# A change to a kernel

A Trainium2 kernel in Tile for eight cores. Each change is traced through the code before it is run; then its result is given, and at the end why.

## The inputs

From the reference program:

~~~python
kernel_name = 'mk_decoder_preln_d1_seqx_r8_758483'
~~~

The reference program's inputs, by name, type and shape, before any split over the cores:

~~~text
x: bfloat16 [16, 56, 128]
ctx_768: bfloat16 [16, 1500, 96]
L0_attn_W_qkv: bfloat16 [128, 384]
L0_attn_b_qkv: bfloat16 [384]
L0_attn_W_out: bfloat16 [128, 128]
L0_attn_b_out: bfloat16 [128]
L0_xattn_Wq: bfloat16 [128, 1024]
L0_xattn_Wkv: bfloat16 [96, 2048]
L0_xattn_Wproj: bfloat16 [1024, 128]
L0_xattn_bproj: bfloat16 [128]
L0_ffn_gate_w: bfloat16 [8, 128]
L0_ffn_ln_gamma: bfloat16 [128]
L0_ffn_ln_beta: bfloat16 [128]
L0_ffn_fc1s: bfloat16 [8, 512, 128]
L0_ffn_b1s: bfloat16 [8, 512]
L0_ffn_fc2s: bfloat16 [8, 128, 512]
L0_ffn_b2s: bfloat16 [8, 128]
~~~

## The kernel

This version passes the check below.

~~~python
import numpy as np
import ml_dtypes
import concourse.bass as bass
from concourse import mybir
F32 = mybir.dt.float32
BF = mybir.dt.bfloat16
FH = mybir.dt.float16
ALU = mybir.AluOpType
ACTF = mybir.ActivationFunctionType
AX = mybir.AxisListType
ENG = mybir.EngineType
EPS = 1e-5
ALL = [list(range(8))]
TIE = 2.0 ** -37
LO, HI = 1e-25, 1e18
def input_shard_spec():
    m = ("core_a", "core_b", "hbm")
    return {
        "x": (m, None, None),
        "ctx_768": (m, None, None),
        "L0_xattn_Wq": (None, m),
        "L0_xattn_Wproj": (m, None),
        "L0_ffn_fc1s": (m, None, None),
        "L0_ffn_fc2s": (m, None, None),
        "L0_ffn_b1s": (m, None),
    }
def _consts():
    p = np.arange(128)
    c = np.zeros((128, 16), np.float32)
    for j in range(4):
        c[:, j] = ((p // 8) % 4 == j)
    c[:, 4] = p < 127
    c[:, 5] = p == 127
    c[:, 6] = p % 64 < 56
    q = p % 64
    for e in range(8):
        c[:, 8 + e] = ((q < 24) & (q % 8 == e)) * 1.0 - ((q >= 32) & (q < 56) & ((q - 32) % 8 == e)) + ((q >= 56) & (q < 60))
    t = np.arange(896)
    idx = np.stack([-(t // 128) * 128 * TIE, -(t % 128) * TIE]).astype(ml_dtypes.bfloat16)
    own = np.zeros((8, 128, 128), np.float32)
    for r in range(8):
        i = 112 * r + np.where(p < 64, np.minimum(p, 55), 56 + np.minimum(p - 64, 55))
        for h in (0, 64):
            own[r, h:h + 24], own[r, h + 56:h + 58] = 1, 1
            own[r, h + 58], own[r, h + 59] = (i // 128) * 128 * TIE, (i % 128) * TIE
    own = own.astype(ml_dtypes.bfloat16)
    eo = np.zeros((128, 2, 56), np.float16)
    for b in range(2):
        for s in range(56):
            eo[64 * b + s, s % 2, 28 * b + s // 2] = 1
    return c, idx, own, eo
def kernel(tc, ins, outs):
    nc = tc.nc
    V, S, G, T, SY = nc.vector, nc.scalar, nc.gpsimd, nc.tensor, nc.sync
    out = outs[0]
    ins = {k: v[tuple(slice(None) for _ in v.shape)] for k, v in ins.items()}
    cnp, inp, onp, enp = _consts()
    ctab = nc.inline_tensor(cnp, name="ctab")
    itab = nc.inline_tensor(inp, name="itab")
    otab = nc.inline_tensor(onp, name="otab")
    etab = nc.inline_tensor(enp.reshape(128, 112), name="etab")
    with tc.sbuf_pool(name="sb", bufs=1) as sb, tc.psum_pool(name="ps", bufs=1) as ps, \
            tc.manual_schedule(engines={ENG.PE, ENG.DVE, ENG.Activation, ENG.SP, ENG.Pool}):
        def t(shape, dt, name, tag=None, bufs=None):
            return sb.tile(shape, dt, name=name, tag=tag or name, bufs=bufs or 1)
        def psS(name, shape=(128, 2, 512), dt=F32):
            return ps.tile(list(shape), dt, name=name, tag="S", bufs=2)
        def psO(i, name, shape=(128, 512), dt=F32):
            return ps.tile(list(shape), dt, name=name, tag=f"O{i}", bufs=1)
        def psM(shape, dt, name):
            return ps.tile(shape, dt, name=name, tag="M", bufs=2)
        def gather(dst, src):
            with tc.collective(replica_groups=ALL, shared_outs=[dst], sems=1) as cc:
                (rv,) = cc.sems
                cc.remote_dma_broadcast_einops(dst, src, remote_sem=rv, repeat="R p f -> S p R f")
                cc.wait_inc(rv, 16, acquire=[dst])
        xs = t([128, 128], BF, "xs")
        xflat = ins["x"].rearrange("b s d -> (b s) d")
        V.memset(xs[96:128, :], 0.0)
        wz = t([128, 512], BF, "wz")
        V.memset(wz[:], 0.0)
        def warm(dst, n, cols=512):
            for _ in range(n):
                T.matmul(dst[:, 0:cols], lhsT=wz[:, 0:128], rhs=wz[:, 0:cols], start=True, stop=True)
        SY.dma_start(xs[0:64, :], xflat[0:64])
        S.dma_start(xs[64:120, :], xflat[56:112])
        cst = t([128, 16], F32, "cst")
        SY.dma_start(cst[:], ctab[:, :])
        wqkv = t([128, 384], BF, "wqkv")
        S.dma_start(wqkv[:], ins["L0_attn_W_qkv"][:, :])
        wq2 = t([128, 128], BF, "wq2")
        SY.dma_start(wq2[:], ins["L0_xattn_Wq"][:, :])
        wp2 = t([128, 128], BF, "wp2")
        SY.dma_start(wp2[:], ins["L0_xattn_Wproj"][:, :])
        S.preload_act_table(ACTF.Exp)
        ident = t([128, 128], BF, "ident")
        V.memset(ident[:], 1.0)
        rows = t([3, 128], BF, "rows")
        rowp = t([1, 256], BF, "rowp")
        G.affine_select(out=ident[:], in_=ident[:], pattern=[[-1, 128]], compare_op=ALU.is_equal, fill=0.0, base=0, channel_multiplier=1)
        G.dma_start(rows[:], ins["L0_attn_b_qkv"].rearrange("(a b) -> a b", a=3))
        y1 = [t([125, 12, 97], BF, f"y{b}") for b in range(2)]
        G.memset(y1[0][:, :, 96:97], 1.0)
        G.memset(y1[1][:, :, 96:97], 1.0)
        P1 = t([128, 904], BF, "P1")
        G.memset(P1[:, 896:904], 1.0)
        pid = G.partition_id()
        identf = t([128, 128], F32, "identf")
        G.tensor_copy(identf[:], ident[:])
        identh = t([128, 128], FH, "identh")
        mhalf = t([128, 1], F32, "mhalf")
        V.memset(mhalf[:], -0.5)
        onesf = t([128, 128], BF, "onesf")
        G.memset(onesf[:], 1.0)
        ones1 = t([1, 128], BF, "ones1")
        V.memset(ones1[:], 1.0)
        v9 = t([128, 16, 9], FH, "v9")
        V.memset(v9[:], 0.0)
        V.memset(v9[0:56, :, 8:9], 1.0)
        V.memset(v9[64:120, :, 8:9], 1.0)
        oT = t([96, 16, 2, 64], FH, "oT")
        V.memset(oT[:, :, :, 56:64], 0.0)
        V.tensor_copy(identh[:], ident[:])
        wout = t([128, 128], BF, "wout")
        ysrc = [ins["ctx_768"][b].rearrange("(p t) c -> p t c", t=12) for b in range(2)]
        SY.dma_start(y1[0][0:112, :, 0:96], ysrc[0][0:112])
        SY.dma_start(y1[0][112:125, :, 0:96], ysrc[0][112:125])
        SY.dma_start(wout[:], ins["L0_attn_W_out"][:, :])
        f1 = t([128, 4, 128], BF, "f1")
        SY.dma_start(f1[:], ins["L0_ffn_fc1s"][0].rearrange("(c p) d -> p c d", p=128))
        f2 = t([128, 512], BF, "f2")
        SY.dma_start(f2[:], ins["L0_ffn_fc2s"][0])
        g8 = t([8, 128], BF, "g8")
        SY.dma_start(g8[:], ins["L0_ffn_gate_w"][:, :])
        rows2 = t([2, 128], BF, "rows2")
        SY.dma_start(rows2[0:1, :], ins["L0_ffn_ln_gamma"].unsqueeze(0))
        SY.dma_start(rows2[1:2, :], ins["L0_ffn_ln_beta"].unsqueeze(0))
        SY.dma_start(y1[1][0:112, :, 0:96], ysrc[1][0:112])
        SY.dma_start(y1[1][112:125, :, 0:96], ysrc[1][112:125])
        b1r = t([128, 512], BF, "b1r")
        SY.dma_start(b1r[:], ins["L0_ffn_b1s"][0].partition_broadcast(128))
        wk2 = t([96, 128], BF, "wk2")
        wv2 = t([96, 128], BF, "wv2")
        G.dma_start(wk2[:], ins["L0_xattn_Wkv"][:, bass.ds(pid * 128, 128)])
        def norm(src, tag, mid=None):
            st = t([128, 6], F32, tag + "st")
            mv = t([128, 2], F32, tag + "mv")
            ve = t([128, 1], F32, tag + "ve")
            rs = t([128, 1], F32, tag + "rs")
            V.bn_stats(st[:], src)
            V.bn_aggr(mv[:], st[:])
            V.tensor_scalar(ve[:], mv[:, 1:2], EPS, None, op0=ALU.add)
            G.tensor_tensor(rs[:], ve[:], mhalf[:], ALU.pow)
            if mid is not None:
                mid()
            xn = t([128, 128], FH, tag + "xn")
            V.tensor_scalar(xn[:], src, mv[:, 0:1], rs[:], op0=ALU.subtract, op1=ALU.mult)
            return xn
        xn = norm(xs[:], "l1")
        G.dma_start(wv2[:], ins["L0_xattn_Wkv"][:, bass.ds(pid * 128 + 1024, 128)])
        G.dma_start(rowp[:, 0:128], ins["L0_attn_b_out"].unsqueeze(0))
        G.dma_start(rowp[:, 128:256], ins["L0_xattn_bproj"].unsqueeze(0))
        w0 = psS("w0")[:, 0, :]
        warm(w0, 8)
        warm(w0, 1, 256)
        pr = psS("pr", (128, 3), BF)
        T.transpose(pr[:], rows[:], ident[0:3, 0:3])
        cols = t([128, 5], F32, "cols")
        S.copy(cols[:, 0:3], pr[:])
        cq = t([128, 1], F32, "cq")
        S.activation(cq[:], cols[:, 0:1], ACTF.Copy, scale=cst[:, 3:4])
        pt = psM([128, 128], FH, "pt1")
        T.transpose(pt[:], xn[:], identh[:])
        xnT = t([128, 128], FH, "xnT")
        V.tensor_copy(xnT[:], pt[:])
        warm(w0, 1, 256)
        pq_ = psM([128, 128], F32, "pq_")
        T.matmul(pq_[:], lhsT=wqkv[:, 0:128], rhs=xnT[:], start=True, stop=True)
        pk_ = psO(0, "pk_", (128, 128))
        T.matmul(pk_[:], lhsT=wqkv[:, 128:256], rhs=xnT[:], start=True, stop=True)
        pq2 = psO(1, "pq2", (128, 128))
        T.matmul(pq2[:], lhsT=wqkv[:, 0:128], rhs=xnT[:], start=True, stop=True)
        pv = psM([128, 128], F32, "pv")
        T.matmul(pv[:], lhsT=xnT[:], rhs=wqkv[:, 256:384], start=True, stop=True)
        qm = t([128, 3, 128], FH, "qm")
        qm3 = t([128, 128], FH, "qm3")
        kT = t([128, 128], FH, "kT")
        V.scalar_tensor_tensor(out=qm[:], in0=pq_[:].unsqueeze(1).to_broadcast([128, 3, 128]), scalar=cols[:, 0:1],
                               in1=cst[:, 0:3].unsqueeze(2).to_broadcast([128, 3, 128]), op0=ALU.add, op1=ALU.mult)
        S.activation(kT[:], pk_[:], ACTF.Identity, bias=cols[:, 1:2])
        S.activation(qm3[:], pq2[:], ACTF.Identity, scale=cst[:, 3:4], bias=cq[:])
        V.tensor_scalar(v9[:, :, 0:8], pv[:].rearrange("p (h d) -> p h d", d=8), cst[:, 6:7], None, op0=ALU.mult)
        warm(w0, 3)
        for half in range(2):
            s1 = psS(f"s1{half}")
            for g2 in range(2):
                g = half * 2 + g2
                gr = slice(32 * g, 32 * g + 32)
                for b in range(2):
                    T.matmul(s1[64 * b:64 * b + 64, g2, 0:168].rearrange("p (j q) -> p j q", j=3),
                             lhsT=kT[gr, 64 * b:64 * b + 64], rhs=qm[gr, :, 64 * b:64 * b + 56], start=True, stop=True)
                    T.matmul(s1[64 * b:64 * b + 64, g2, 168:224],
                             lhsT=kT[gr, 64 * b:64 * b + 64], rhs=qm3[gr, 64 * b:64 * b + 56], start=True, stop=True)
            S.activation(P1[:, half * 448:half * 448 + 448].rearrange("p (g c) -> p g c", g=2), s1[:, :, 0:224], ACTF.Exp)
        w1 = psO(1, "w1")
        warm(w1, 3)
        o1 = psM([128, 16, 9], F32, "o1")
        for h in range(16):
            for b in range(2):
                T.matmul(o1[64 * b:64 * b + 64, h, :], lhsT=P1[64 * b:64 * b + 64, h * 56:h * 56 + 64],
                         rhs=v9[64 * b:64 * b + 64, h, :], start=True, stop=True)
        gm = t([8, 1], F32, "gm")
        gc = t([8, 128], F32, "gc")
        gT = t([128, 8], F32, "gT")
        py0 = psS("py0", (96, 2, 8, 128), BF)
        def y0t(lo, hi):
            for k in range(lo, hi):
                T.transpose(py0[:, k // 6, k % 6, 0:125], y1[0][:, k, 0:96], ident[0:125, 0:125])
        pw = psM([128, 320], BF, "pw")
        T.transpose(pw[:, 0:128], wq2[:], ident[:])
        T.transpose(pw[:, 128:224], wk2[:], ident[0:96, 0:96])
        T.transpose(pw[:, 224:320], wv2[:], ident[0:96, 0:96])
        wT = t([128, 320], BF, "wT")
        S.copy(wT[:], pw[:])
        y0t(0, 4)
        warm(w1, 1)
        rcall = t([128, 30], F32, "rcall")
        rc1 = rcall[:, 0:16]
        V.reciprocal(rc1, o1[:, :, 8])
        on1 = t([128, 16, 8], FH, "on1")
        V.tensor_tensor(on1[:], o1[:, :, 0:8], rc1.unsqueeze(2).to_broadcast([128, 16, 8]), ALU.mult)
        pam = [psO(i, f"pam{i}") for i in range(2)]
        aw = t([128, 2, 96], FH, "aw")
        mw = t([96, 2, 128], FH, "mw")
        for i in range(2):
            r = slice(64 * i, 64 * i + 64)
            T.matmul(pam[i][:, 0:96], lhsT=wT[r, 0:128], rhs=wT[r, 128:224], start=True, stop=True)
            S.copy(aw[:, i, :], pam[i][:, 0:96])
        awa = t([128, 8, 192], FH, "awa")
        mwa = t([96, 8, 256], FH, "mwa")
        gather(awa[:], aw[:].rearrange("p a c -> p (a c)"))
        V.reduce_sum(gm[:], g8[:], axis=AX.X)
        V.tensor_scalar(gc[:], g8[:], 128.0, gm[:], op0=ALU.mult, op1=ALU.subtract)
        pa = psM([128, 128], FH, "pa")
        T.transpose(pa[:], on1[:].rearrange("p h d -> p (h d)"), identh[:])
        aT = t([128, 128], FH, "aT")
        V.tensor_scalar(aT[:], pa[:], cols[:, 2:3], float(1.0 / np.sqrt(128.0)), op0=ALU.add, op1=ALU.mult)
        y0t(4, 8)
        po = psM([128, 128], F32, "po")
        T.matmul(po[:], lhsT=ones1[:], rhs=rowp[:, 0:128], start=True, stop=False)
        T.matmul(po[:], lhsT=aT[:], rhs=wout[:], start=False, stop=True)
        x1 = t([128, 128], F32, "x1")
        V.tensor_tensor(x1[:], po[:], xs[:], ALU.add)
        y0t(8, 12)
        pgx = psM([128, 512], F32, "pgx")
        pgc = pgx[:, 0:8]
        T.transpose(pgc, gc[:], identf[0:8, 0:8])
        S.mul(gT[:], pgc, 1.0 / 128.0)
        for i in range(2):
            r = slice(64 * i, 64 * i + 64)
            T.matmul(pam[i][0:96, 128:256], lhsT=wT[r, 224:320], rhs=wp2[r, :], start=True, stop=True)
        yT = [t([97, 12, 128], BF, f"yT{b}") for b in range(2)]
        for i in range(2):
            S.copy(mw[:, i, :], pam[i][0:96, 128:256])
        S.copy(yT[0][0:96, :, 0:125].rearrange("p (a k) c -> p a k c", a=2), py0[:, :, 0:6, 0:125])
        C1 = t([128, 128], FH, "C1")
        G.affine_select(out=C1[:], in_=ident[:], pattern=[[0, 128]], compare_op=ALU.not_equal, fill=-1.0, base=-127, channel_multiplier=1)
        warm(pgx[:, 128:512], 1, 384)
        def mid():
            py = psO(0, "py10", (96, 6, 128), BF)
            for k in range(6):
                T.transpose(py[:, k, 0:125], y1[1][:, k, 0:96], ident[0:125, 0:125])
            V.tensor_copy(yT[1][0:96, 0:6, 0:125], py[:, :, 0:125])
        xn2 = norm(x1[:], "l2", mid)
        gather(mwa[:], mw[:].rearrange("p a c -> p (a c)"))
        pr2 = psM([128, 2], BF, "pr2")
        T.transpose(pr2[:], rows2[:], ident[0:2, 0:2])
        S.copy(cols[:, 3:5], pr2[:])
        LW = t([128, 128], FH, "LW")
        fT = t([128, 1024], FH, "fT")
        fraw = t([128, 512], BF, "fraw")
        fw = t([128, 8, 1024], FH, "fw")
        pf = psS("pf", (128, 2, 1024), BF)
        for c in range(4):
            T.transpose(pf[:, 0, 128 * c:128 * c + 128], f1[:, c, :], ident[:])
        for c in range(4):
            T.transpose(pf[:, 1, 128 * c:128 * c + 128], f2[:, 128 * c:128 * c + 128], ident[:])
        S.copy(fraw[:], pf[:, 0, 0:512])
        py11 = psO(1, "py11", (96, 6, 128), BF)
        for k in range(6):
            T.transpose(py11[:, k, 0:125], y1[1][:, 6 + k, 0:96], ident[0:125, 0:125])
        S.copy(yT[1][0:96, 6:12, 0:125], py11[:, :, 0:125])
        warm(pgx[:, 128:512], 1, 256)
        pt2 = psM([128, 128], FH, "pt2")
        T.transpose(pt2[:], xn2[:], identh[:])
        xn2T = t([128, 128], FH, "xn2T")
        V.tensor_copy(xn2T[:], pt2[:])
        qT = [[t([96, 448], FH, f"qT{b}{i}") for i in range(2)] for b in range(2)]
        def queries(b, i, eng):
            pq = psM([96, 448], F32, f"pq{b}{i}") if b == 0 else psO(i, f"pq{b}{i}", (96, 448))
            for k in range(8):
                h = 8 * i + k
                T.matmul(pq[:, k * 56:k * 56 + 56], lhsT=awa[:, h // 2, 96 * (h % 2):96 * (h % 2) + 96],
                         rhs=xn2T[:, 64 * b:64 * b + 56], start=True, stop=True)
            (eng.copy if eng is S else eng.tensor_copy)(qT[b][i][:], pq[:])
        queries(0, 0, V)
        queries(0, 1, S)
        V.tensor_copy(fT[:, 512:1024], pf[:, 1, 0:512])
        b2r = t([128, 1024], BF, "b2r")
        G.memset(b2r[:], 0.0)
        SY.dma_start(b2r[0:1, :], ins["L0_ffn_b2s"].rearrange("e d -> (e d)").unsqueeze(0))
        EO = t([128, 112], FH, "EO")
        SY.dma_start(EO[:], etab[:, :])
        spa = t([128, 8, 112], BF, "spa")
        G.memset(spa[:], 1.0)
        for h in (0, 64):
            SY.dma_start(spa[h + 56:h + 58].rearrange("p r f -> p (r f)"), itab[:, :])
        own = t([128, 128], BF, "own")
        G.dma_start(own[:], otab[bass.ds(pid, 1)].rearrange("r p f -> (r p) f"))
        sel = [t([128, 128], BF, f"sel{e}") for e in range(8)]
        EF = t([128, 112], F32, "EF")
        G.tensor_copy(EF[:], EO[:])
        hs = [t([128, 4, 2, 64], FH, f"hs{i}") for i in range(4)]
        for i in range(4):
            G.memset(hs[i][:, :, :, 56:64], 0.0)
        def side(i):
            if i in (0, 1):
                queries(1, i, V)
            if i == 2:
                V.tensor_scalar(LW[:], C1[:], cols[:, 3:4], None, op0=ALU.mult)
                V.tensor_copy(LW[:, 127:128], cols[:, 4:5])
            if i == 5:
                pf3 = psM([128, 512], F32, "pf3")
                T.matmul(pf3[:], lhsT=LW[:], rhs=fraw[:], start=True, stop=True)
                V.scalar_tensor_tensor(out=fT[:, 0:512], in0=b1r[:], scalar=cst[:, 5:6], in1=pf3[:], op0=ALU.mult, op1=ALU.add)
                gather(fw[:], fT[:])
        on1b = t([128, 3, 96], FH, "on1b")
        on = [t([128, 7, 96], FH, f"on{b}") for b in range(2)]
        rc = [[rcall[:, 16 + 7 * b + 4 * i:20 + 7 * b + 3 * i] for i in range(2)] for b in range(2)]
        oo = {}
        Ps = {}
        def smm(b, k):
            s2 = psS(f"s2{b}_{k}")
            for i in range(2):
                T.matmul(s2[0:125, i, 0:448], lhsT=yT[b][0:96, k, 0:125], rhs=qT[b][i][:], start=True, stop=True)
            P = t([125, 896], BF, f"P{b}_{k}", tag="P", bufs=5)
            S.activation(P[:].rearrange("p (a c) -> p a c", a=2), s2[0:125, :, 0:448], ACTF.Exp, scale=0.125)
            Ps[b, k] = P
        def pvmm(b, k):
            if k == 0:
                oo[b] = [psO(i, f"oo{b}{i}") if b == 0 else psM([128, 512], F32, f"oo{b}{i}") for i in range(2)]
            P = Ps.pop((b, k))
            for j in range(7):
                bank, col = (0, j) if j < 4 else (1, j - 4)
                T.matmul(oo[b][bank][:, col * 97:col * 97 + 97], lhsT=P[:, 128 * j:128 * j + 128], rhs=y1[b][:, k, :],
                         start=(k == 0 and j in (0, 4)), stop=(k == 11), skip_group_check=True)
        def normalize(b):
            for i, lo, n in ((0, 0, 4), (1, 4, 3)):
                o3 = oo[b][i][:, 0:97 * n].rearrange("p (j c) -> p j c", c=97)
                V.reciprocal(rc[b][i], o3[:, :, 96])
                V.tensor_tensor(on[b][:, lo:lo + n, :], o3[:, :, 0:96], rc[b][i].unsqueeze(2).to_broadcast([128, n, 96]), ALU.mult)
        pend = []
        for i in range(24):
            b, k = divmod(i, 12)
            smm(b, k)
            pend.append((b, k))
            lag = 2
            while len(pend) > lag:
                pvmm(*pend.pop(0))
                if pend[0] == (1, 0):
                    normalize(0)
            side(i)
            if i == 16:
                tc.mark_branch_hint_location("guard", hint=0, engines=[ENG.PE])
        pot0 = psO(0, "pot0", (96, 896), FH)
        for j in range(7):
            T.transpose(pot0[:, 128 * j:128 * j + 128], on[0][:, j, :], identh[:])
        V.tensor_copy(oT[:, :, 0, 0:56], pot0[:].rearrange("p (h s) -> p h s", s=56))
        for bk in pend:
            pvmm(*bk)
        w2 = psS("w2")[:, 0, :]
        warm(w2, 1)
        o3 = [oo[1][i][:, 0:97 * n].rearrange("p (j c) -> p j c", c=97) for i, n in ((0, 4), (1, 3))]
        for i in range(2):
            V.reciprocal(rc[1][i], o3[i][:, :, 96])
        for j in range(3):
            S.activation(on1b[:, j, :], o3[1][:, j, 0:96], ACTF.Copy, scale=rc[1][1][:, j:j + 1])
        V.tensor_tensor(on[1][:, 0:4, :], o3[0][:, :, 0:96], rc[1][0].unsqueeze(2).to_broadcast([128, 4, 96]), ALU.mult)
        ck = t([128, 30], F32, "ck")
        cnt = t([128, 1], F32, "cnt")
        flag = t([1, 1], mybir.dt.int32, "flag")
        V.tensor_scalar(ck[:], rcall[:], LO, HI, op0=ALU.max, op1=ALU.min)
        V.scalar_tensor_tensor(out=ck[:], in0=ck[:], scalar=1.0, in1=rcall[:], op0=ALU.mult, op1=ALU.is_equal, accum_out=cnt[:])
        pota = psO(1, "pota", (96, 512), FH)
        for j in range(4):
            T.transpose(pota[:, 128 * j:128 * j + 128], on[1][:, j, :], identh[:])
        V.tensor_copy(oT[:, 0:9, 1, 0:56], pota[:, 0:504].rearrange("p (h s) -> p h s", s=56))
        potb = psS("potb", (96, 512), FH)
        for j in range(3, 7):
            T.transpose(potb[:, 128 * j - 384:128 * j - 256], on[1][:, 3, :] if j == 3 else on1b[:, j - 4, :], identh[:])
        S.copy(oT[:, 9:16, 1, 0:56], potb[:, 120:512].rearrange("p (h s) -> p h s", s=56))
        S.preload_act_table(ACTF.Gelu_apprx_tanh)
        pfl = psM([1, 1], F32, "pfl")
        T.matmul(pfl[:], lhsT=cnt[:], rhs=mhalf[:], start=True, stop=True)
        V.tensor_scalar(flag[:], pfl[:], 1924.0, 2.0, op0=ALU.add, op1=ALU.mult)
        px = psM([128, 128], F32, "px")
        x2 = t([128, 128], F32, "x2")
        T.matmul(px[:], lhsT=ones1[:], rhs=rowp[:, 128:256], start=True, stop=False)
        for h in range(16):
            T.matmul(px[:], lhsT=oT[:, h].rearrange("p b s -> p (b s)"), rhs=mwa[:, h // 2, 128 * (h % 2):128 * (h % 2) + 128], start=False, stop=(h == 15))
        bad = nc.values_load(flag[0:1, 0:1], min_val=0, max_val=7680)
        def stable():
            for b in range(2):
                G.memset(yT[b][96:97], 1.0)
            sc = t([128, 16, 56], F32, "sc")
            mx = t([128, 16], F32, "mx")
            Pq = t([128, 16, 64], BF, "Pq")
            V.memset(Pq[:, :, 56:64], 0.0)
            for half in range(2):
                ss = psS(f"ss{half}")
                for g2 in range(2):
                    g = half * 2 + g2
                    gr = slice(32 * g, 32 * g + 32)
                    for j in range(4):
                        for b in range(2):
                            q = qm[gr, j, 64 * b:64 * b + 64] if j < 3 else qm3[gr, 64 * b:64 * b + 64]
                            T.matmul(ss[64 * b:64 * b + 64, g2, 56 * j:56 * j + 56], lhsT=q, rhs=kT[gr, 64 * b:64 * b + 56], start=True, stop=True)
                h8 = slice(8 * half, 8 * half + 8)
                for g2 in range(2):
                    h4 = slice(8 * half + 4 * g2, 8 * half + 4 * g2 + 4)
                    sv = ss[:, g2, 0:224].rearrange("p (j k) -> p j k", j=4)
                    V.tensor_reduce(mx[:, h4], sv, axis=AX.X, op=ALU.max)
                    V.tensor_tensor(sc[:, h4], sv, mx[:, h4].unsqueeze(2).to_broadcast([128, 4, 56]), ALU.subtract)
                S.activation(Pq[:, h8, 0:56], sc[:, h8], ACTF.Exp)
            vb = []
            for b in range(2):
                pvb = psO(b, f"pvb{b}")
                v_ = t([128, 16, 9], FH, f"vb{b}")
                for h2 in range(2):
                    T.matmul(pvb[64 * h2:64 * h2 + 64, 0:128], lhsT=xnT[:, 64 * b:64 * b + 64], rhs=wqkv[:, 256:384], start=True, stop=True)
                V.tensor_scalar(v_[:, :, 0:8], pvb[:, 0:128].rearrange("p (h d) -> p h d", d=8), cst[:, 6:7], None, op0=ALU.mult)
                V.tensor_copy(v_[:, :, 8:9], cst[:, 6:7].unsqueeze(1).to_broadcast([128, 16, 1]))
                vb.append(v_)
            os_ = [psO(h2, f"os{h2}") for h2 in range(2)]
            rs_ = t([128, 8, 2], F32, "rs_")
            ons = t([128, 8, 2, 8], FH, "ons")
            Pt = t([128, 128], BF, "Pt")
            Pqv = Pq[:].rearrange("p h k -> p (h k)")
            vf = t([128, 2, 18], FH, "vf")
            onr = t([128, 8, 18], F32, "onr")
            with tc.For_i(0, 8) as hp:
                pp = psS("pp", (128, 2, 1024), BF)
                T.transpose(pp[:, 0, 0:128], Pqv[:, bass.ds(hp * 128, 128)], ident[:])
                V.tensor_copy(Pt[:], pp[:, 0, 0:128])
                for b in range(2):
                    V.tensor_copy(vf[:, b, :], vb[b][:].rearrange("p h d -> p (h d)")[:, bass.ds(hp * 18, 18)])
                for h2 in range(2):
                    hr = slice(64 * h2, 64 * h2 + 64)
                    for b in range(2):
                        T.matmul(os_[h2][64 * b:64 * b + 64, 0:9], lhsT=Pt[hr, 64 * b:64 * b + 64], rhs=vf[hr, b, 9 * h2:9 * h2 + 9], start=True, stop=True)
                    V.tensor_copy(onr[:, bass.ds(hp, 1), 9 * h2:9 * h2 + 9], os_[h2][:, 0:9].unsqueeze(1))
            for h2 in range(2):
                ov_ = onr[:, :, 9 * h2:9 * h2 + 9]
                V.reciprocal(rs_[:, :, h2], ov_[:, :, 8])
                V.tensor_tensor(ons[:, :, h2, :], ov_[:, :, 0:8], rs_[:, :, h2].unsqueeze(2).to_broadcast([128, 8, 8]), ALU.mult)
            pas = psM([128, 128], FH, "pas")
            T.transpose(pas[:], ons[:].rearrange("p a h d -> p (a h d)"), identh[:])
            aTs = t([128, 128], FH, "aTs")
            V.tensor_scalar(aTs[:], pas[:], cols[:, 2:3], float(1.0 / np.sqrt(128.0)), op0=ALU.add, op1=ALU.mult)
            pos = psM([128, 128], F32, "pos")
            T.matmul(pos[:], lhsT=ones1[:], rhs=rowp[:, 0:128], start=True, stop=False)
            T.matmul(pos[:], lhsT=aTs[:], rhs=wout[:], start=False, stop=True)
            V.tensor_tensor(x1[:], pos[:], xs[:], ALU.add)
            xns = norm(x1[:], "l2s")
            pts = psM([128, 128], FH, "pts")
            T.transpose(pts[:], xns[:], identh[:])
            V.tensor_copy(xn2T[:], pts[:])
            qF = [t([97, 896], FH, f"qF{b}") for b in range(2)]
            onS = t([128, 7, 96], FH, "onS")
            rcs = t([128, 7], F32, "rcs")
            mm = t([128, 2], F32, "mm")
            nm = t([128, 1], FH, "nm")
            Pf = t([125, 896], BF, "Pf")
            with tc.For_i(0, 8) as c:
                pqs = psO(0, "pqs", (96, 2, 128))
                for i in range(2):
                    T.matmul(pqs[:, i, :], lhsT=awa[:, bass.ds(c, 1), 96 * i:96 * i + 96].rearrange("p a c -> p (a c)"), rhs=xn2T[:], start=True, stop=True)
                for b in range(2):
                    V.tensor_copy(qF[b][0:96, bass.ds(c * 112, 112)].rearrange("p (a s) -> p a s", a=2), pqs[:, :, 64 * b:64 * b + 56])
            for b in range(2):
                pm = psM([1, 896], FH, f"pm{b}")
                with tc.For_i(0, 7) as j:
                    sa = psS(f"sa{b}")
                    sb_ = psS(f"sb{b}")
                    for k3 in range(3):
                        dst = sa[:, k3, 0:500] if k3 < 2 else sb_[:, 0, 0:500]
                        T.matmul(dst.rearrange("p (a c) -> p a c", a=4), lhsT=qF[b][0:96, bass.ds(j * 128, 128)],
                                 rhs=yT[b][0:96, 4 * k3:4 * k3 + 4, 0:125], start=True, stop=True)
                    V.tensor_reduce(mm[:, 0:1], sa[:, :, 0:500], axis=AX.XY, op=ALU.max)
                    V.tensor_reduce(mm[:, 1:2], sb_[:, 0, 0:500], axis=AX.X, op=ALU.max)
                    V.tensor_scalar(nm[:], mm[:, 0:1], mm[:, 1:2], -1.0, op0=ALU.max, op1=ALU.mult)
                    T.transpose(pm[0:1, bass.ds(j * 128, 128)], nm[:], identh[:])
                V.tensor_copy(qF[b][96:97, :], pm[:])
                of = [psO(i, f"of{b}{i}") for i in range(2)]
                for i in range(2):
                    T.matmul(of[i][:, 0:388], lhsT=wz[:, 0:128], rhs=wz[:, 0:388], start=True, stop=False, skip_group_check=True)
                with tc.For_i(0, 12) as k:
                    sx = psS(f"sx{b}")
                    for i in range(2):
                        T.matmul(sx[0:125, i, 0:448], lhsT=yT[b][:, bass.ds(k, 1), 0:125].rearrange("p a c -> p (a c)"), rhs=qF[b][:, 448 * i:448 * i + 448], start=True, stop=True)
                    S.activation(Pf[:].rearrange("p (a c) -> p a c", a=2), sx[0:125, :, 0:448], ACTF.Exp, scale=0.125)
                    for j in range(7):
                        bank, col = (0, j) if j < 4 else (1, j - 4)
                        T.matmul(of[bank][:, col * 97:col * 97 + 97], lhsT=Pf[:, 128 * j:128 * j + 128], rhs=y1[b][:, bass.ds(k, 1), :].rearrange("p a c -> p (a c)"),
                                 start=False, stop=False, skip_group_check=True)
                for i, lo, n in ((0, 0, 4), (1, 4, 3)):
                    o4 = of[i][:, 0:97 * n].rearrange("p (j c) -> p j c", c=97)
                    V.reciprocal(rcs[:, lo:lo + n], o4[:, :, 96])
                    V.tensor_tensor(onS[:, lo:lo + n, :], o4[:, :, 0:96], rcs[:, lo:lo + n].unsqueeze(2).to_broadcast([128, n, 96]), ALU.mult)
                pot = psM([96, 896], FH, f"pots{b}")
                with tc.For_i(0, 7) as j:
                    T.transpose(pot[:, bass.ds(j * 128, 128)], onS[:, bass.ds(j, 1), :].rearrange("p a c -> p (a c)"), identh[:])
                V.tensor_copy(oT[:, :, b, 0:56], pot[:].rearrange("p (h s) -> p h s", s=56))
            T.matmul(px[:], lhsT=ones1[:], rhs=rowp[:, 128:256], start=True, stop=False, skip_group_check=True)
            oTv = oT[:].rearrange("p h b s -> p (h b s)")
            with tc.For_i(0, 8) as c:
                for i in range(2):
                    T.matmul(px[:], lhsT=oTv[:, bass.ds(c * 256 + 128 * i, 128)], rhs=mwa[:, bass.ds(c, 1), 128 * i:128 * i + 128].rearrange("p a c -> p (a c)"),
                             start=False, stop=False, skip_group_check=True)
            S.preload_act_table(ACTF.Gelu_apprx_tanh)
        with tc.If(bad != 0, preferred_fallthrough_block=True, label="guard"):
            stable()
        V.tensor_tensor(x2[:], px[:], x1[:], ALU.add)
        pxt = psM([128, 128], F32, "pxt")
        T.transpose(pxt[:], x2[:], identf[:])
        w4 = psS("w4")[:, 0, :]
        warm(w4, 2)
        x2T = t([128, 128], F32, "x2T")
        S.copy(x2T[:], pxt[:])
        st3 = t([128, 6], F32, "st3")
        mv3 = t([128, 2], F32, "mv3")
        V.bn_stats(st3[:], x2[:])
        V.bn_aggr(mv3[:], st3[:])
        ve3 = t([128, 2], F32, "ve3")
        V.tensor_scalar(ve3[:, 0:1], mv3[:, 1:2], EPS, None, op0=ALU.add)
        V.tensor_scalar(ve3[:, 1:2], mv3[:, 1:2], 1.0 + EPS, EPS * EPS, op0=ALU.mult, op1=ALU.add)
        rs3 = t([128, 2], F32, "rs3")
        G.tensor_tensor(rs3[:], ve3[:], mhalf[:].to_broadcast([128, 2]), ALU.pow)
        pg = psS("pg", (128, 8))
        T.matmul(pg[:], lhsT=x2T[:], rhs=gT[:], start=True, stop=True)
        oe = [psO(i, f"oe{i}") for i in range(2)]
        for i in range(2):
            T.matmul(oe[i][:], lhsT=onesf[:], rhs=b2r[:, 512 * i:512 * i + 512], start=True, stop=False, skip_group_check=True)
        v3 = t([128, 3, 8], F32, "v3")
        th = t([128, 8], F32, "th")
        S.activation(th[:], pg[:], ACTF.Tanh, scale=rs3[:, 0:1])
        z = t([128, 128], FH, "z")
        V.tensor_scalar(z[:], x2[:], mv3[:, 0:1], rs3[:, 1:2], op0=ALU.subtract, op1=ALU.mult)
        u = t([128, 128], F32, "u")
        xu = t([128, 128], F32, "xu")
        pz = psM([128, 128], FH, "pz")
        T.transpose(pz[:], z[:], identh[:])
        zT = t([128, 128], FH, "zT")
        S.activation(zT[:], pz[:], ACTF.Identity, scale=cst[:, 4:5], bias=cst[:, 5:6])
        V.tensor_scalar(v3[:, 0, :], th[:], 1.0, 0.5, op0=ALU.add, op1=ALU.mult)
        vb = v3[:].rearrange("p a e -> p (a e)").bitcast(BF).rearrange("p (n two) -> p n two", two=2)[:, :, 1]
        V.tensor_tensor(v3[:, 1, :], v3[:, 0, :], vb[:, 0:8], ALU.subtract)
        V.tensor_tensor(v3[:, 2, :], v3[:, 1, :], vb[:, 8:16], ALU.subtract)
        warm(w4, 1)
        V.tensor_scalar(u[:], x2[:], mv3[:, 0:1], rs3[:, 0:1], op0=ALU.subtract, op1=ALU.mult)
        psp = psM([128, 128], BF, "psp")
        for h in (0, 32, 96):
            T.transpose(psp[h:h + 24, :], vb, ident[:])
        warm(w4, 1)
        spT = t([24, 112], BF, "spT")
        V.tensor_copy(spT[:].rearrange("p (b s) -> p b s", b=2), psp[0:24, :].rearrange("p (b s) -> p b s", b=2)[:, :, 0:56])
        gather(spa[0:24], spT[:])
        for h in (32, 96):
            V.tensor_copy(own[h:h + 24, :], psp[h:h + 24, :])
        for e in range(4):
            V.tensor_scalar(sel[e][:], own[:], cst[:, 8 + e:9 + e], None, op0=ALU.mult)
        V.tensor_copy(spa[64:88], spa[0:24])
        V.tensor_tensor(xu[:], x2[:], u[:], ALU.add)
        Ev = t([128, 4, 112], FH, "Ev")
        for e in range(4, 8):
            G.tensor_scalar(sel[e][:], own[:], cst[:, 8 + e:9 + e], None, op0=ALU.mult)
        for e in range(4):
            G.tensor_scalar(Ev[:, e, :], EO[:], v3[:, 0, 4 + e:5 + e], None, op0=ALU.mult)
        oes = [t([128, 4, 128], FH, f"oes{i}") for i in range(2)]
        zv = zT[:].rearrange("p (b s) -> p b s", b=2)[:, :, 0:56]
        def fc1(e):
            ph = psS(f"ph{e}")[:, 0, 0:448] if e < 2 else psM([128, 448], F32, f"ph{e}")[:]
            for c in range(4):
                T.matmul(ph[:, 112 * c:112 * c + 112].rearrange("p (b s) -> p b s", b=2),
                         lhsT=fw[:, e, 128 * c:128 * c + 128], rhs=zv, start=True, stop=True)
            S.activation(hs[e % 4][:, :, :, 0:56], ph.rearrange("p (c b s) -> p c b s", b=2, s=56), ACTF.Gelu_apprx_tanh)
        def fc2(e):
            for c in range(4):
                T.matmul(oe[e // 4][:, (e % 4) * 128:(e % 4) * 128 + 128], lhsT=hs[e % 4][:, c].rearrange("p b s -> p (b s)"),
                         rhs=fw[:, e, 512 + 128 * c:640 + 128 * c], start=False, stop=(c == 3), skip_group_check=True)
        dw = [t([128, 112], FH, f"dw{e}") for e in range(8)]
        acts = (5, 7)
        rank = [t([128, 2], F32, f"rank{e}") for e in range(8)]
        dds = {}
        def dmm(e):
            if e in acts:
                dds[e] = [psM([128, 448], F32, f"dd{e}{i}") for i in range(2)]
                ap = [d[:] for d in dds[e]]
            else:
                dds[e] = psS(f"dd{e}")
                ap = [dds[e][:, i, 0:448] for i in range(2)]
            for i in range(2):
                r = slice(64 * i, 64 * i + 64)
                T.matmul(ap[i], lhsT=sel[e][r], rhs=spa[r, 4 * i:4 * i + 4, :], start=True, stop=True)
        def rk(e):
            dd = dds.pop(e)
            if e in acts:
                for i in range(2):
                    jk = t([128, 448], BF, f"jk{e}{i}", tag="jka", bufs=1)
                    S.activation(jk[:], dd[i][:], ACTF.Sign, accum_out=rank[e][:, i:i + 1])
            else:
                jk = t([128, 2, 448], BF, f"jk{e}", tag="jkv", bufs=2)
                V.tensor_scalar(jk[:], dd[:, :, 0:448], 0.0, None, op0=ALU.is_gt, op1=ALU.add, accum_out=rank[e][:, 0:1])
        def weigh(e):
            thr = 111.5
            if e in acts:
                th_ = t([128, 1], F32, f"thr{e}")
                V.tensor_scalar(th_[:], rank[e][:, 1:2], -1.0, -672.0, op0=ALU.mult, op1=ALU.add)
                thr = th_[:]
            if e < 4:
                w = t([128, 1], F32, f"w{e}")
                V.scalar_tensor_tensor(out=w[:], in0=rank[e][:, 0:1], scalar=thr, in1=v3[:, 0, e:e + 1], op0=ALU.is_lt, op1=ALU.mult)
                G.tensor_scalar(dw[e][:], EO[:], w[:], None, op0=ALU.mult)
            else:
                V.scalar_tensor_tensor(out=dw[e][:], in0=rank[e][:, 0:1].to_broadcast([128, 112]), scalar=thr,
                                       in1=Ev[:, e - 4, :], op0=ALU.is_lt, op1=ALU.mult)
        def comb(e, stop=False):
            for i in range(2):
                T.matmul(res[i][:], lhsT=dw[e][:, 56 * i:56 * i + 56], rhs=oes[e // 4][:, e % 4, :], start=False, stop=stop, skip_group_check=True)
        for e in range(4):
            fc1(e)
        fc2(0)
        dmm(0)
        rk(0)
        fc2(1)
        dmm(1)
        rk(1)
        fc1(4)
        fc2(2)
        fc1(5)
        fc2(3)
        weigh(0)
        dmm(2)
        rk(2)
        S.copy(oes[0][:], oe[0][:].rearrange("p (e d) -> p e d", e=4))
        fc1(6)
        fc2(4)
        weigh(1)
        dmm(3)
        rk(3)
        fc1(7)
        fc2(5)
        weigh(2)
        dmm(4)
        rk(4)
        fc2(6)
        dmm(5)
        rk(5)
        fc2(7)
        weigh(3)
        dmm(6)
        rk(6)
        S.copy(oes[1][:], oe[1][:].rearrange("p (e d) -> p e d", e=4))
        dmm(7)
        rk(7)
        weigh(4)
        res = [psO(i, f"res{i}", (56, 128)) for i in range(2)]
        for i in range(2):
            T.matmul(res[i][:], lhsT=EF[:, 56 * i:56 * i + 56], rhs=xu[:], start=True, stop=False, skip_group_check=True)
        for e in range(5):
            comb(e)
        weigh(5)
        comb(5)
        weigh(6)
        comb(6)
        weigh(7)
        comb(7, True)
        ro = t([56, 256], BF, "ro")
        V.tensor_copy(ro[:, 0:128], res[0][:])
        S.copy(ro[:, 128:256], res[1][:])
        every = t([56, 8, 256], BF, "every")
        gather(every[:], ro[:])
        ov = out.rearrange("(r b) s e -> r (b s e)", r=8).rearrange("r (p f) -> p r f", f=256)
        SY.dma_start(ov, every[:])
~~~

## The check

Each version is built for the chip and then run in the instruction-level simulator with its race detector on. The run must end, and the outputs must be finite and agree with the reference within bounds. A version can fail by a data race, a semaphore race, a deadlock, NaN or inf, wrong values, a read of memory that it has not written, or a refusal by the build. The simulator fills memory that was never written with NaN and refuses most reads of bytes that still belong to an earlier tile. Tile gives a tile its slot at its first write; tiles of one tag take their slots in the order in which the code first writes them, while other ready work may be reordered; a deadlock over slots is found when the kernel is built.

## Change 1, to the kernel above

~~~diff
--- before.py
+++ after.py
@@ -422,15 +422,13 @@
                     g = half * 2 + g2
                     gr = slice(32 * g, 32 * g + 32)
                     for j in range(4):
-                        for b in range(2):
-                            q = qm[gr, j, 64 * b:64 * b + 64] if j < 3 else qm3[gr, 64 * b:64 * b + 64]
-                            T.matmul(ss[64 * b:64 * b + 64, g2, 56 * j:56 * j + 56], lhsT=q, rhs=kT[gr, 64 * b:64 * b + 56], start=True, stop=True)
+                        T.matmul(ss[:, g2, 128 * j:128 * j + 128], lhsT=qm[gr, j, :] if j < 3 else qm3[gr, :], rhs=kT[gr, :], start=True, stop=True)
                 h8 = slice(8 * half, 8 * half + 8)
-                for g2 in range(2):
-                    h4 = slice(8 * half + 4 * g2, 8 * half + 4 * g2 + 4)
-                    sv = ss[:, g2, 0:224].rearrange("p (j k) -> p j k", j=4)
-                    V.tensor_reduce(mx[:, h4], sv, axis=AX.X, op=ALU.max)
-                    V.tensor_tensor(sc[:, h4], sv, mx[:, h4].unsqueeze(2).to_broadcast([128, 4, 56]), ALU.subtract)
+                for b in range(2):
+                    tr = slice(64 * b, 64 * b + 64)
+                    sv = ss[tr].rearrange("p g (j k) -> p (g j) k", j=4)[:, :, 64 * b:64 * b + 56]
+                    V.tensor_reduce(mx[tr, h8], sv, axis=AX.X, op=ALU.max)
+                    V.tensor_tensor(sc[tr, h8], sv, mx[tr, h8].unsqueeze(2).to_broadcast([64, 8, 56]), ALU.subtract)
                 S.activation(Pq[:, h8, 0:56], sc[:, h8], ACTF.Exp)
             vb = []
             for b in range(2):
@@ -480,16 +478,16 @@
             rcs = t([128, 7], F32, "rcs")
             mm = t([128, 2], F32, "mm")
             nm = t([128, 1], FH, "nm")
-            Pf = t([125, 896], BF, "Pf")
+            Pf = [t([125, 896], BF, f"Pf{b}") for b in range(2)]
             with tc.For_i(0, 8) as c:
                 pqs = psO(0, "pqs", (96, 2, 128))
                 for i in range(2):
                     T.matmul(pqs[:, i, :], lhsT=awa[:, bass.ds(c, 1), 96 * i:96 * i + 96].rearrange("p a c -> p (a c)"), rhs=xn2T[:], start=True, stop=True)
                 for b in range(2):
                     V.tensor_copy(qF[b][0:96, bass.ds(c * 112, 112)].rearrange("p (a s) -> p a s", a=2), pqs[:, :, 64 * b:64 * b + 56])
-            for b in range(2):
-                pm = psM([1, 896], FH, f"pm{b}")
-                with tc.For_i(0, 7) as j:
+            pm = [psO(b, f"pm{b}", (1, 896), FH) for b in range(2)]
+            with tc.For_i(0, 7) as j:
+                for b in range(2):
                     sa = psS(f"sa{b}")
                     sb_ = psS(f"sb{b}")
                     for k3 in range(3):
@@ -499,28 +497,32 @@
                     V.tensor_reduce(mm[:, 0:1], sa[:, :, 0:500], axis=AX.XY, op=ALU.max)
                     V.tensor_reduce(mm[:, 1:2], sb_[:, 0, 0:500], axis=AX.X, op=ALU.max)
                     V.tensor_scalar(nm[:], mm[:, 0:1], mm[:, 1:2], -1.0, op0=ALU.max, op1=ALU.mult)
-                    T.transpose(pm[0:1, bass.ds(j * 128, 128)], nm[:], identh[:])
-                V.tensor_copy(qF[b][96:97, :], pm[:])
-                of = [psO(i, f"of{b}{i}") for i in range(2)]
+                    T.transpose(pm[b][0:1, bass.ds(j * 128, 128)], nm[:], identh[:])
+            for b in range(2):
+                V.tensor_copy(qF[b][96:97, :], pm[b][:])
+            of = [[psO(i, f"of0{i}") for i in range(2)], [psM([128, 512], F32, "of10"), psS("of11", (128, 512))]]
+            for b in range(2):
                 for i in range(2):
-                    T.matmul(of[i][:, 0:388], lhsT=wz[:, 0:128], rhs=wz[:, 0:388], start=True, stop=False, skip_group_check=True)
-                with tc.For_i(0, 12) as k:
+                    T.matmul(of[b][i][:, 0:388], lhsT=wz[:, 0:128], rhs=wz[:, 0:388], start=True, stop=False, skip_group_check=True)
+            with tc.For_i(0, 12) as k:
+                for b in range(2):
                     sx = psS(f"sx{b}")
                     for i in range(2):
                         T.matmul(sx[0:125, i, 0:448], lhsT=yT[b][:, bass.ds(k, 1), 0:125].rearrange("p a c -> p (a c)"), rhs=qF[b][:, 448 * i:448 * i + 448], start=True, stop=True)
-                    S.activation(Pf[:].rearrange("p (a c) -> p a c", a=2), sx[0:125, :, 0:448], ACTF.Exp, scale=0.125)
+                    S.activation(Pf[b][:].rearrange("p (a c) -> p a c", a=2), sx[0:125, :, 0:448], ACTF.Exp, scale=0.125)
                     for j in range(7):
                         bank, col = (0, j) if j < 4 else (1, j - 4)
-                        T.matmul(of[bank][:, col * 97:col * 97 + 97], lhsT=Pf[:, 128 * j:128 * j + 128], rhs=y1[b][:, bass.ds(k, 1), :].rearrange("p a c -> p (a c)"),
+                        T.matmul(of[b][bank][:, col * 97:col * 97 + 97], lhsT=Pf[b][:, 128 * j:128 * j + 128], rhs=y1[b][:, bass.ds(k, 1), :].rearrange("p a c -> p (a c)"),
                                  start=False, stop=False, skip_group_check=True)
+            for b in range(2):
                 for i, lo, n in ((0, 0, 4), (1, 4, 3)):
-                    o4 = of[i][:, 0:97 * n].rearrange("p (j c) -> p j c", c=97)
+                    o4 = of[b][i][:, 0:97 * n].rearrange("p (j c) -> p j c", c=97)
                     V.reciprocal(rcs[:, lo:lo + n], o4[:, :, 96])
                     V.tensor_tensor(onS[:, lo:lo + n, :], o4[:, :, 0:96], rcs[:, lo:lo + n].unsqueeze(2).to_broadcast([128, n, 96]), ALU.mult)
-                pot = psM([96, 896], FH, f"pots{b}")
-                with tc.For_i(0, 7) as j:
-                    T.transpose(pot[:, bass.ds(j * 128, 128)], onS[:, bass.ds(j, 1), :].rearrange("p a c -> p (a c)"), identh[:])
-                V.tensor_copy(oT[:, :, b, 0:56], pot[:].rearrange("p (h s) -> p h s", s=56))
+                pot = psS(f"pots{b}", (96, 2048), FH)
+                for j in range(7):
+                    T.transpose(pot[:, j * 128:j * 128 + 128], onS[:, j, :], identh[:])
+                V.tensor_copy(oT[:, :, b, 0:56], pot[:, 0:896].rearrange("p (h s) -> p h s", s=56))
             T.matmul(px[:], lhsT=ones1[:], rhs=rowp[:, 128:256], start=True, stop=False, skip_group_check=True)
             oTv = oT[:].rearrange("p h b s -> p (h b s)")
             with tc.For_i(0, 8) as c:
~~~

### Trace

1. Hunks in diff order.
 a. Self-attention scores in `stable()`: eight 64-column matmuls per group become four full ones into `ss[:, g2, 128 * j:128 * j + 128]`. The max and the subtraction go by batch half (`tr`) instead of by `g2`. Touches `ss` (tag S), `mx`, `sc`.
 b. `Pf` becomes two SBUF tiles.
 c. `pm` moves from tag M to O0 and O1, and the `b` loop moves inside the 7-trip loop.
 d. `of` becomes four tiles: O0, O1, one of M, one of S. The `b` loop moves inside the 12-trip loop.
 e. `pot` moves from M to S with shape (96, 2048) FH, and its loop is unrolled.

2. Hunk a, shapes. `qm[gr, j, :]` is [32, 128] and `kT[gr, :]` is [32, 128], so each output is [128, 128] with K = 32. Columns run to 128·3+128 = 512 fp32, which is exactly one 2 KiB bank per `g2`. Do two row tiles ever write one bank? For half 0, g = 0 writes bank 0 of the slot and g = 1 writes bank 1; for half 1, g = 2 and g = 3 do the same in another tile. Each bank sees one row group only, so the row-tile collision that the Trainium skill's PSUM page warns of does not arise. Each matmul has `start=True` and clears bits over the whole bank, but nothing here accumulates and data stay.

3. Does hunk a read unwritten bytes? `kT`, `qm` and `qm3` are written over all 128 columns by `S.activation(kT[:], ...)`, `V.scalar_tensor_tensor(out=qm[:], ...)` and `S.activation(qm3[:], ...)`. Their source `xs` is complete: rows 96 to 127 are zeroed, then 0 to 63 and 64 to 119 are loaded. Nothing NaN enters the new cross-batch columns.

4. Does the new view pick the right scores? `ss[tr]` is p, g (stride 512), k (512). Splitting gives j of stride 128, and (g j) merges to 8 steps of 128 since 4·128 = 512. The slice `64 * b:64 * b + 56` takes the keys of batch b. For b = 1, half = 1, partition 70, index 6: g2 = 1, j = 2, so g = 3 and head 14 = 8 + 6, which is `h8` entry 6. The old code put the same product there. Both halves b cover partitions 0–127, so `mx[:, h8]` and `sc[:, h8]` are fully written before `S.activation(Pq[:, h8, 0:56], ...)`.

5. Operand legality in hunk a. The subtraction has one PSUM input (`sv`) and one SBUF input (`mx`), both starting at partition 64b, so at most one PSUM tensor is present and the two-SBUF-inputs hang rule is not met. The broadcast is [64, 8, 56], matching `sv`. Each read spans two banks of one tile, as the reduction over `sa[:, :, 0:500]` also does. All 8 matmuls precede the reads, and Tile orders them by their accesses.

6. Hunk b. One extra [125, 896] bf16 tile adds 1792 bytes per partition. The largest tiles (`fw` 16384, `P` 8960, `yT` 6144, `y1` 4656, `hs` 4096, `mwa` 4096) sum to about 43 KiB; the rest are a few KiB or less each, so the 208 KiB limit is far off. The names `Pf0` and `Pf1` meet no other tile name.

7. Hunk c, slots. Before the loop, O0 held `pqs` and O1 held `os_[1]`; both have had their last read, in `V.tensor_copy(qF[b][0:96, ...])` and `V.tensor_copy(onr[...])`. `pm[0]` and `pm[1]` are 896·2 = 1792 bytes, inside a bank. First trip, j = 0: `sa0` and `sb0` take both S slots, the reductions read them, `nm` is made, and the transpose writes `pm[0][0:1, 0:128]`. Then `sa1` needs a slot. Could it wait forever? `sa0` is last read by the first reduction, which depends only on `sa0`'s matmuls, so the slot returns; `sb0` likewise. Trip 3 writes columns 384–511 and trip 6 writes 768–895, all even starts with 128 elements, so the 2-byte transpose pairs are aligned words.

8. `mm` and `nm` are shared by the two b in one trip. Does b = 1 overwrite `nm` under the transpose of b = 0? The write to `nm` follows that PE read in the code, and Tile records the write-after-read and waits. It cannot cycle: the transpose of b = 0 needs only the `nm` of b = 0. After the loop both rows are copied to `qF[b][96:97, :]`, so row 96 is written for both b before the k loop uses all 97 rows.

9. Hunk d, the bank count. PSUM is S 2×2, O0, O1, M 2: eight banks. `of00` and `of01` take O0 and O1 after the two `pm` copies, which do not depend on them. `of10` needs an M slot: `px` holds one through the guard, since it is read after it by `V.tensor_tensor(x2[:], px[:], ...)`. Is the other free? `pfl`, `pas`, `pos` and `pts` have all been read before, and `pm` and `pot` no longer use M, so yes.

10. `of11` takes one S slot and keeps it through the 12 trips, leaving one for `sx0` and `sx1`. Does this stall? Trip 0: `sx0` gets the slot, the exponential reads it into `Pf[0]`, the seven matmuls feed `of[0]`. `sx1` waits only for that exponential, which depends on nothing later. Trip 1 starts past the back edge, after `sx1` was read. Trip 11 is alike. One slot is serial but sufficient, with no cycle.

11. Do the four accumulators disturb each other? Each lives in its own bank: O0, O1, one M bank, the first bank of one S slot. `sx` lies in the other S slot. The `wz` matmuls with `start=True` write zeros over 0:388 and set the bits there; all later ones have `start=False` and reach columns up to 4·97 = 388 or 3·97 = 291. No `start=True` matmul touches these banks during the loop, so sums survive. Interleaving b is therefore harmless; the quantity per b is the old one.

12. Hunk e. `pot` is 2048·2 = 4096 bytes, an S slot exactly; its writes end at byte 1792, in the first bank. For b = 0, `of11` still holds one S slot and `pots0` takes the other, free after the last `sx1`. For b = 1, `of11` is read by the reciprocal and the multiply first, and `pots0` is read by its copy, so `pots1` finds a slot. `onS` and `rcs` are reused for b = 1; the write to `onS` waits on the transposes of b = 0. Each transpose is [128, 96] to [96, 128], FH with `identh`, written before `pot[:, 0:896]` is read.

13. After the guard, `w4`, `pxt` and `oe` need S, M and O. All `of`, `pot` and `pm` tiles have their last reads inside `stable()`, and `pxt` can take the M slot left by `of10`. If the guard is not taken, none of the changed code executes and only the build matters.

14. Weighing: no collision, lost bit, unwritten read or slot cycle was found. The riskiest new access is `of11` held in tag S across the loop while `sx0` and `sx1` share the last slot; `S.activation(Pf[b][:]..., sx[0:125, :, 0:448], ...)`, which frees that slot without needing a later tile, closes it. The residue is a builder rule about tiles held across loops that the printed lines do not show. The forecast is a pass.

Verdict before the run: it passes the check (chance of passing: 87 in 100).

### Result

The version passed the check.

## Why change 1 passed

A near version deadlocked:

~~~text
concourse.bass_interp.DeadlockException: Deadlock detected!
Tile pm0_977 (needed by I-979, BassTileLoopBlock from kernel.py::489) is waiting for a slot of tag 'M' of pool 'ps' (bufs=2); only 1 of that tag's slots is held (by px_817), but this control-flow block can't start until as many are free as its body uses.
If the tiles on a line above must be live at the same time, raise bufs= for their tag or give some of them another tag.
Core 0, ins I-1009, InstTensorCopy from kernel.py::502 deadlocked waiting for instruction I-999, InstMatmult from kernel.py::500 to complete in instruction I-1009
[cut]
~~~

From that version to this one:

~~~diff
--- before.py
+++ after.py
@@ -486,5 +486,5 @@
                 for b in range(2):
                     V.tensor_copy(qF[b][0:96, bass.ds(c * 112, 112)].rearrange("p (a s) -> p a s", a=2), pqs[:, :, 64 * b:64 * b + 56])
-            pm = [psM([1, 896], FH, f"pm{b}") for b in range(2)]
+            pm = [psO(b, f"pm{b}", (1, 896), FH) for b in range(2)]
             with tc.For_i(0, 7) as j:
                 for b in range(2):
@@ -501,5 +501,5 @@
             for b in range(2):
                 V.tensor_copy(qF[b][96:97, :], pm[b][:])
-            of = [[psO(i, f"of0{i}") if b == 0 else psM([128, 512], F32, f"of1{i}") for i in range(2)] for b in range(2)]
+            of = [[psO(i, f"of0{i}") for i in range(2)], [psM([128, 512], F32, "of10"), psS("of11", (128, 512))]]
             for b in range(2):
                 for i in range(2):
~~~

The tight place is PSUM slots. Tag M has `bufs=2`, and `px` holds one slot through the guard, because `V.tensor_tensor(x2[:], px[:], x1[:], ALU.add)` reads it afterwards. One M slot is therefore left for anything inside `stable()`.

Merging the two b loops makes the per-b tiles live together, so a pair on M cannot fit. The near version had `psM([1, 896], FH, f"pm{b}")` for both b. The message shows `pm0_977`, needed by the loop block, waiting for an M slot, with only one slot held, by `px_817`: the block cannot start until as many slots are free as its body uses, which is two here. That rule comes from the message.

Here `psO(b, f"pm{b}", (1, 896), FH)` puts the pair on O0 and O1, after the last reads of `pqs` and `os_`.

The accumulators follow the same count. `of00` and `of01` take O0 and O1 once the `pm` copies are done, `of10` takes the single free M slot, and `of11` takes one of the two S slots. The other S slot serves `sx0`, then `sx1`, since the exponential that frees it needs no later tile. The near version's pair of `of1{i}` on M would have met the same shortage, but the printed part of its message names only `pm0` as waiting; that second stall is not run.

On a chip. No chip run of this version is shown, and a pass in the simulator leaves that open.

The trace in hindsight. The forecast was right. Steps 7, 9 and 10 decided it: `pm` sits on O0 and O1, `px` keeps one M slot, `of10` takes the other, and one S slot suffices for `sx0` and `sx1`.

The pass settles the doubt left in step 14 about tiles held across loops. Step 7 argued slot return tile by tile and did not count what a loop block needs free before it starts; counted so, the 7-trip loop needs at most two S slots, O0 and O1, all free by then, and the 12-trip loop needs the one remaining S slot. Step 6 gave part of its space total only as an estimate, far from the limit, and its list of the largest tiles left out `oT` and `every`, 4096 bytes per partition each.

To carry over. When loops over b are merged so that both iterations' PSUM tiles live at once, count for each tag the slots already held from outside (here `px` on M) plus those that the loop body needs before it can start.
